# A change to a kernel

A Trainium2 kernel in raw Bass. Each change is traced through the code before it is run; then its result is given, and at the end why.

## The inputs

From the reference program:

~~~python
kernel_name = 'mk_gnn_resnorm_d1_gnn_r8_608c05'
~~~

The reference program's inputs, by name, type and shape:

~~~text
x: float32 [6250, 256]
src: int32 [200000]
dst: int32 [200000]
L0_gnn_W_gc: float32 [256, 256]
L0_gnn_b_gc: float32 [256]
L0_gnn_W_res: float32 [256, 256]
L0_gnn_b_res: float32 [256]
L0_gnn_Wg: float32 [256, 64]
L0_gnn_bg: float32 [64]
L0_gnn_w1: float32 [64, 256, 512]
L0_gnn_b1: float32 [64, 512]
L0_gnn_w2: float32 [64, 512, 256]
L0_gnn_b2: float32 [64, 256]
L0_gnn_gamma: float32 [256]
L0_gnn_beta: float32 [256]
~~~

## The kernel

This version passes the check below. Parts that the changes do not touch are left out, as marked.

~~~python
import concourse.bass as bass
from concourse import mybir
from contextlib import ExitStack
F32 = mybir.dt.float32
BF16 = mybir.dt.bfloat16
I32 = mybir.dt.int32
U32 = mybir.dt.uint32
I16 = mybir.dt.int16
ALU = mybir.AluOpType
ACT = mybir.ActivationFunctionType
AX = mybir.AxisListType
P = 128
N, D, EDGES = 6250, 256, 200000
H, EX, TOPK, CAP = 512, 64, 2, 1024
BN_EPS = LN_EPS = 1e-5
NT = -(-N // P)
LAST = N - (NT - 1) * P
NPAD = NT * P
EB = -(-EDGES // (P * P))
EFULL = EDGES // P
ETAIL = EDGES - EFULL * P
CPG = 8
COLS = EB * P
GCOLS = COLS // CPG
RING = 6
HOTS = 2
GROUPS = -(-EDGES // (P * CPG))
STEPS = -(-GROUPS // RING)
LASTQ = GROUPS - (STEPS - 1) * RING
LASTJ = -(-EDGES // P) - (GROUPS - 1) * CPG
HB = 32
HQ = 2
SLOTCH = CAP // P
SC = EX * SLOTCH
MAIN = 3
TG = 7
NB = NT // TG
PAD_SRC = NPAD - 1
PAD_DST = 50 * P
UNUSED = 1.0e6
DVE_NORMS = 4
DK, HK = D // P, H // P
LO = P
HI = NPAD // LO
HBATCH = -(-(-(-EDGES // P)) // HB)
def graph_moe_kernel(nc, x, src, dst, W_gc, b_gc, W_res, b_res, Wg, bg, w1, b1, w2, b2, gamma, beta, out):
    ctx = ExitStack()
    with ctx:
        def sb(name, shape, dt=F32):
            return ctx.enter_context(nc.sbuf_tensor(name, shape, dt))
        def sem(name):
            return ctx.enter_context(nc.semaphore(name))
        table = nc.dram_tensor("table", (NPAD, D), F32, kind="Internal").ap()
        nodes = nc.dram_tensor("nodes", (NPAD, D), F32, kind="Internal").ap()
        y2 = nc.dram_tensor("y2", (TOPK * NPAD, D), F32, kind="Internal").ap()
# ... lines 56 to 71 left out
        acc_flat = acc[:, :, :].rearrange("p t d -> p (t d)")
        raw_src = acc_flat[:, 0:COLS].bitcast(I32).rearrange("p (b e) -> p b e", e=P)
        raw_dst = acc_flat[:, COLS:2 * COLS].bitcast(I32).rearrange("p (b e) -> p b e", e=P)
        srcT = sb("srcT", [P, COLS])
        dstT = sb("dstT", [P, COLS])
        high0 = RING // 2 * CPG * (D + 1)
        stage = sb("stage", [P, high0 + CPG * P])
        ring_low = sb("ring", [P, RING // 2, CPG, D + 1])
        ring_high = stage[:, 0:high0].rearrange("p (q j r) -> p q j r", q=RING // 2, j=CPG)
        ring_idx = sb("ring_idx", [P, RING, CPG], I32)
        hot_low = sb("hot", [P, CPG, P])
        hot = (hot_low[:, :, :], stage[:, high0:high0 + CPG * P].rearrange("p (j d) -> p j d", j=CPG))
        slots = sb("slots", [P, 2, SC], I32)
        hotx = slots[:, :, :].rearrange("p a s -> p (a s)").bitcast(F32).rearrange("p (j d) -> p j d", j=CPG)
        loT = hot_low[:, :, :].rearrange("p j d -> p (j d)")[:, 0:COLS // 2].bitcast(BF16)
        hiT = slots[:, 0:2, :].rearrange("p a s -> p (a s)").bitcast(F32)[:, 0:COLS // 2].bitcast(BF16)
        dstx = sb("dstx", [P, CPG])
        dstq = sb("dstq", [P, HOTS, CPG])
        neg_tile = sb("neg_tile", [P, NT])
        neg_base = sb("neg_base", [P, GCOLS])
        mnmx = sb("mnmx", [P, 2, EB])
        rng_f = sb("rng_f", [EB, 2, P // CPG])
        rng_i = sb("rng_i", [EB, 2, P // CPG], I32)
        rng = sb("rng", [1, 2, GCOLS])
        code = sb("code", [1, GCOLS], I32)
        deg = sb("deg", [P, NT])
        rs = sb("rs", [P, NT])
        tmp = sb("tmp", [P, NT])
        mS = sb("mS", [P, D])
        xS = sb("xS", [P, D])
        tS = sb("tS", [P, 4, P])
        yS = sb("yS", [P, D])
        ytS = sb("ytS", [P, DK, P])
        lg = sb("lg", [P, EX])
        v8 = sb("v8", [P, 8])
        i8 = sb("i8", [P, 8], U32)
        i8f = sb("i8f", [P, TOPK])
        pick = sb("pick", [P, TOPK, EX], BF16)
        picked = sb("picked", [P, EX], BF16)
        taken = sb("taken", [P, EX], BF16)
        tri = sb("tri", [P, P], BF16)
        ones_b = sb("ones_b", [P, P], BF16)
        junk = sb("junk", [P, TOPK, EX], BF16)
        rk = sb("rk", [P, TOPK])
        rki = sb("rki", [P, 3, TOPK], I32)
        rkf = sb("rkf", [P, 2, TOPK])
        qs = sb("qs", [P, TOPK])
# ... lines 119 to 128 left out
        nch_f = sb("nch_f", [1, EX])
        nch_i = sb("nch_i", [1, EX], I32)
        b1r = sel[0:EX, :, :].rearrange("p k s -> p (k s)").bitcast(F32)
        b1T = sb("b1T", [P, HK, EX])
# ... lines 133 to 140 left out
        def piece(n):
            taken_to[0] += n
            return arena[:, taken_to[0] - n:taken_to[0]]
        xg_pair = piece(2 * MAIN * D).rearrange("p (b k d) -> p b k d", b=2, k=MAIN)
        x30 = 4 * DK * H + 2 * D
        xg = [xg_pair[:, 0, :, :], xg_pair[:, 1, :, :],
              stage[:, x30:x30 + MAIN * D].rearrange("p (k d) -> p k d", k=MAIN)]
        AHEAD = len(xg)
# ... lines 149 to 156 left out
        outx = mS
        mean, var, vroot, scale = xS, yS, tS[:, 0:DK, :].rearrange("p c r -> p (c r)"), tS[:, DK:2 * DK, :].rearrange("p c r -> p (c r)")
        xtra_idx = sb("xtra_idx", [P, 2], I32)
        stats = srcT[:, 0:TG * 6].rearrange("p (t s) -> p t s", s=6)
        mv = srcT[:, TG * 6:TG * 6 + 2 * NT].rearrange("p (t s) -> p t s", s=2)
        banks = [ctx.enter_context(nc.psum_tensor(f"bank{i}", [P, 512], F32)) for i in range(8)]
# ... lines 163 to 167 left out
        GB = TG * D
        s0 = 3 * GB
        SFX = 656
        sfx = stage[0:1, s0:s0 + 2 * SFX].rearrange("o (a g) -> o a g", a=2)
        code_f = stage[0:1, s0 + 2 * SFX:s0 + 2 * SFX + GCOLS]
        sfx_one = code[:, :].bitcast(F32)
        scaled = [home[:, b * GB:(b + 1) * GB].rearrange("p (t d) -> p t d", t=TG)
                  for home in (stage, ring_flat) for b in range(3)]
        SCALED = len(scaled)
        ini = sem("ini")
        const_p = sem("const_p")
        const_d = sem("const_d")
        src_loaded, dst_loaded, x_loaded, w_loaded = sem("src_loaded"), sem("dst_loaded"), sem("x_loaded"), sem("w_loaded")
        srch_f, dst_f = sem("srch_f"), sem("dst_f")
        tr_done, tr_copied = sem("tr_done"), sem("tr_copied")
        hots_ready, hist_mm = sem("hots_ready"), sem("hist_mm")
        mm_tr, mm_red, mm_row, nb_done = sem("mm_tr"), sem("mm_red"), sem("mm_row"), sem("nb_done")
        deg_ready, deg_sqrt, rs_ready = sem("deg_ready"), sem("deg_sqrt"), sem("rs_ready")
        h_ready = sem("h_ready")
        ha_ready, table_first, table_rest = sem("ha_ready"), sem("table_first"), sem("table_rest")
        acc_zero, numbers_ready = sem("acc_zero"), sem("numbers_ready")
        code_ready = sem("code_ready")
        idx_ready = sem("idx_ready")
        gath = [sem(f"gath{q}") for q in range(RING)]
        hot_ready, group_mm, acc_added = sem("hot_ready"), sem("group_mm"), sem("acc_added")
        high_ones = sem("high_ones")
        hotx_ready, groupx_mm = sem("hotx_ready"), sem("groupx_mm")
        nd_recip, nd_root = sem("nd_recip"), sem("nd_root")
        nd_deg, nd_sqrt, nd_in, nd_tr, nd_t = sem("nd_deg"), sem("nd_sqrt"), sem("nd_in"), sem("nd_tr"), sem("nd_t")
        nd_proj, nd_y, nd_yst, nd_ytr, nd_yt, nd_logit = (sem("nd_proj"), sem("nd_y"), sem("nd_yst"), sem("nd_ytr"),
                                                          sem("nd_yt"), sem("nd_logit"))
        nd_pick, nd_rank, nd_sel, nd_slot = sem("nd_pick"), sem("nd_rank"), sem("nd_sel"), sem("nd_slot")
        y2_zeroed = sem("y2_zeroed")
        nd_stored = sem("nd_stored")
        slots_mm, tokens_clear, slots_ready = sem("slots_mm"), sem("tokens_clear"), sem("slots_ready")
        tables_done, gb_in, gap_ready, exp_ready = sem("tables_done"), sem("gb_in"), sem("gap_ready"), sem("exp_ready")
        b1_t = sem("b1_t")
        w1_in, w2_in, b2_in = ([sem(f"{w}_in{par}") for par in range(2)] for w in ("w1", "w2", "b2"))
        gathered = [[sem(f"gathered{b}{k}") for k in range(MAIN)] for b in range(AHEAD)]
        scattered = [[sem(f"scattered{par}{k}") for k in range(MAIN)] for par in range(2)]
        tokens_t, tokens_s, w1_free = sem("tokens_t"), sem("tokens_s"), sem("w1_free")
# ... lines 209 to 213 left out
        xtra_l1, xtra_h, xtra_l2, xtra_out, xtra_scattered = (sem("xtra_l1"), sem("xtra_h"), sem("xtra_l2"), sem("xtra_out"),
                                                              sem("xtra_scattered"))
        xtra_all, pool_starts, act_starts = sem("xtra_all"), sem("pool_starts"), sem("act_starts")
        y2_in = [sem("y2_in0"), sem("y2_in1")]
        combined, mean_mm, centered, squared, sq_used, var_mm = (sem("combined"), sem("mean_mm"), sem("centered"),
                                                                 sem("squared"), sem("sq_used"), sem("var_mm"))
        var_ready, var_sqrt, lnvar_ready, lnvar_sqrt = sem("var_ready"), sem("var_sqrt"), sem("lnvar_ready"), sem("lnvar_sqrt")
        roots_ready, normed_d = sem("roots_ready"), sem("normed_d")
        normed, stored = sem("normed"), sem("stored")
        def nth(e, par):
            return e // 2 if isinstance(e, int) else (e - par) // 2
        def landed(e, par):
            return nth(e, par) * 16 + 16
        def prior_scatter(e, par):
            return nth(e, par) * 16
        def out_bank(k):
            return banks[6 + k % 2][:, 0:D]
        def ring(q):
            return ring_low[:, q, :, :] if q < RING // 2 else ring_high[:, q - RING // 2, :, :]
        iota_ps = banks[5][:, 3 * P:4 * P]
        block = ctx.enter_context(nc.Block())
        T_BANKS = (4, 5, 6, 7)
        NTR = -(-EB // 4)
        LISTS = 3
        def group_code(eng, g):
            return eng.value_load(code[0:1, bass.ds(g, 1)], min_val=0, max_val=(1 << 24) - 1)
        def field(eng, c, k):
            return nc.s_assert_within(eng.snap((c >> (6 * k)) & 63), 0, NT if k > 1 else NT - 1,
                                      skip_runtime_bounds_check_because="the tables hold tiles below NT")
        def a_tile(t):
            return nc.s_assert_within(t, 0, NT - 1, skip_runtime_bounds_check_because="the codes hold tiles below NT")
        DEPTH = 3
        def ticks_of_group(eng, c, tick):
            before = field(eng, c, 2)
            now = field(eng, c, 3)
            with eng.If(now > before):
                i = a_tile(before)
                def behind(k, stage):
                    with eng.If(i > k - 1):
                        stage(nc.s_assert_within(i - k, 0, NT - 1 - k,
                                                 skip_runtime_bounds_check_because="the branch holds it above zero"))
                tick(i, behind)
        def last_ticks(eng, tick):
            i = field(eng, group_code(eng, GROUPS - 1), 3)
            with eng.If(i < NT):
                with eng.Fori(i, NT) as t:
                    t = a_tile(t)
                    def behind(k, stage):
                        with eng.If(t > k - 1):
                            stage(nc.s_assert_within(t - k, 0, NT - 1 - k,
                                                     skip_runtime_bounds_check_because="the branch holds it above zero"))
                    tick(t, behind)
            for t in range(NT, NT + DEPTH):
                def behind(k, stage):
                    if t - k < NT:
                        stage(t - k)
                tick(None, behind)
        def inv_sqrt(dve, r, s, d):
            dve.reciprocal(r, s)
            dve.drain()
            dve.tensor_tensor(s, r, r, ALU.mult)
            dve.drain()
            dve.tensor_tensor(s, s, d, ALU.mult)
            dve.drain()
            dve.tensor_scalar(s, s, -0.5, 1.5, ALU.mult, ALU.add)
            dve.drain()
            dve.tensor_tensor(r, r, s, ALU.mult)
        @block.sync
        def _(sp):
            sp.wait_ge(ini, 1)
            for raw, edges, loaded in ((raw_src, src, src_loaded), (raw_dst, dst, dst_loaded)):
                nb = EB - 1
                sp.dma_start(raw[:, 0:nb, :], edges[0:nb * P * P].rearrange("(b r e) -> r b e", r=P, e=P)).then_inc(loaded, 16)
# ... lines 287 to 297 left out
            sp.dma_start(b1r[:, :], b1).then_inc(w_loaded, 16)
            y2v = y2.rearrange("(p r) d -> p (r d)", p=P)
            with sp.Fori(0, TOPK * NPAD // P // 2) as i:
                sp.dma_start(y2v[:, bass.ds(i * (2 * D), 2 * D)], zeros[:, :]).then_inc(y2_zeroed, 16)
            for g in range(NB):
                sp.wait_ge((h_ready, ha_ready)[g % 2], g // 2 + 1)
                tv = table[g * TG * P:(g + 1) * TG * P, :].rearrange("(t p) r -> p t r", p=P)
                sp.dma_start(tv, scaled[g % SCALED]).then_inc(table_rest if g else table_first, 16)
            def weights(e, par, first):
                if not first:
                    sp.wait_ge(w1_free, e - 1)
                sp.dma_start(w1s[:, par, :, :], w1[bass.ds(e, 1), :, :].rearrange("o (k p) h -> p (o k) h", p=P)).then_inc(w1_in[par], 16)
                if not first:
                    for k in range(MAIN):
                        sp.wait_ge(l2_done[k], e - 1)
                    sp.wait_ge(out_ready, MAIN * e - MAIN + 1)
                sp.dma_start(w2s[:, par, :, :], w2[bass.ds(e, 1), :, :].rearrange("o (j p) d -> p (o j) d", p=P)).then_inc(w2_in[par], 16)
                sp.dma_start(b2s[:, par, :], b2[bass.ds(e, 1), :].rearrange("o d -> (o d)").partition_broadcast(P)).then_inc(b2_in[par], 16)
            sp.wait_ge(slots_mm, 1)
            weights(0, 0, True)
            weights(1, 1, True)
            sp.wait_ge(tables_done, 1)
            sp.dma_start(gb[:, 0, :], gamma.partition_broadcast(P)).then_inc(gb_in, 16)
            sp.dma_start(gb[:, 1, :], beta.partition_broadcast(P)).then_inc(gb_in, 16)
            with sp.Fori(1, EX // 2) as i:
                weights(i * 2, 0, False)
                weights(i * 2 + 1, 1, False)
            for par in range(2):
                for k in range(MAIN):
                    sp.wait_ge(scattered[par][k], 16 * EX // 2)
            sp.wait_ge(xtra_all, 1)
            for k in range(MAIN):
                sp.wait_ge(l2_done[k], EX)
            sp.wait_ge(out_ready, MAIN * EX + 1)
            y2t = y2.rearrange("(k t p) d -> p k t d", k=TOPK, p=P)
            for g in range(NB):
                if g >= 2:
                    sp.wait_ge(combined, g - 1)
                for k in range(TOPK):
                    sp.dma_start(ybuf[:, g % 2, k, :, :], y2t[:, k, g * TG:(g + 1) * TG, :]).then_inc(y2_in[g % 2], 16)
            for g in range(NB):
                sp.wait_ge(normed, g + 1)
                if g == NB - 1:
                    sp.wait_ge(normed_d, 1)
                full = TG if g < NB - 1 else TG - 1
                r = g * TG * P
                sp.dma_start(out[r:r + full * P, :].rearrange("(t p) d -> p t d", p=P), acc[:, g * TG:g * TG + full, 0:D]).then_inc(stored, 16)
            sp.dma_start(out[(NT - 1) * P:N, :], acc[0:LAST, NT - 1, 0:D]).then_inc(stored, 16)
            sp.wait_ge(stored, 16 * (NB + 1))
        @block.gpsimd
        def _(pool):
# ... lines 349 to 361 left out
            pool.reg_mov(node_reg, N - 1)
            pool.reg_mov(row_reg, TOPK * NPAD - 1)
            last_node, last_row = node_reg, row_reg
            def start():
                pool.sem_inc(pool_starts, 1)
            pool.wait_ge(table_first, 16)
            pool.wait_ge(table_rest, 16 * (NB - 1))
            pool.memset(ring_low[:, :, :, D:D + 1], 1.0).then_inc(const_p, 1)
            pool.wait_ge(const_p, 7)
            def gather(it, first, final=False):
                for q in range(LASTQ if final else RING):
                    if first and q == RING // 2:
                        pool.wait_ge(code_ready, 1)
                        pool.memset(ring_high[:, :, :, D:D + 1], 1.0).then_inc(high_ones, 1)
                    pool.wait_ge(idx_ready, it * RING + (q + 1))
                    if not first:
                        pool.wait_ge(acc_added, it * RING + (q - RING + 1))
                    start()
                    for j in range(LASTJ if final and q == LASTQ - 1 else CPG):
                        pool.indirect_dma_start(
                            out=ring(q)[:, j, 0:D], out_offset=None, in_=table[:, :],
                            in_offset=bass.IndirectOffsetOnAxis(ap=ring_idx[:, q, j:j + 1], axis=0)).then_inc(gath[q], 16)
            gather(0, True)
            with pool.Fori(1, STEPS - 1) as it:
                gather(it, False)
            gather(STEPS - 1, False, True)
            pool.wait_ge(y2_zeroed, 16 * (TOPK * NPAD // P // 2))
            pool.wait_ge(acc_added, GROUPS)
            pool.memset(xg_pair[:, :, :, :], 0.0).then_inc(tokens_clear, 1)
            pool.memset(xg[2], 0.0).then_inc(tokens_clear, 1)
            pool.memset(xgx[:, :], 0.0).then_inc(tokens_clear, 1)
            pool.wait_ge(tokens_clear, 3)
            pool.wait_ge(nd_stored, 16 * NT + 16)
            pool.wait_ge(slots_ready, 1)
            def load_slots(e):
                if e >= AHEAD:
                    pool.wait_ge(tokens_t, e - AHEAD + 1)
                    start()
                for k in range(MAIN):
                    col = e * SLOTCH + k
                    pool.indirect_dma_start(
                        out=xg[e % AHEAD][:, k, :], out_offset=None, in_=nodes[:, :],
                        in_offset=bass.IndirectOffsetOnAxis(ap=gidx[:, col:col + 1], axis=0),
                        bounds_check=last_node, oob_is_err=False).then_inc(gathered[e % AHEAD][k], 16)
            def store_slots(e, par):
                for k in range(MAIN):
                    col = e * SLOTCH + k
                    pool.wait_ge(out_ready, e * MAIN + (k + 2))
                    start()
                    pool.indirect_dma_start(
                        out=y2[:, :], out_offset=bass.IndirectOffsetOnAxis(ap=sidx[:, col:col + 1], axis=0),
                        in_=outs[:, par, k, :], in_offset=None,
                        bounds_check=last_row, oob_is_err=False).then_inc(scattered[par][k], 16)
            nextra = pool.alloc_register("pool_nextra")
            pool.reg_mov(nextra, 0)
            def extra_chunks(e, nch):
                with pool.If(nch > MAIN):
                    with pool.Fori(MAIN, nch) as k:
                        col = nc.s_assert_within(k + e * SLOTCH, 0, SC - 1,
                                                 skip_runtime_bounds_check_because="no expert has more than SLOTCH chunks")
                        pool.reg_add(nextra, nextra, 1)
                        n = pool.snap(nextra, min_val=1, max_val=EX * SLOTCH)
                        pool.tensor_copy(xtra_idx[:, 0:1], gidx[:, bass.ds(col, 1)])
                        pool.tensor_copy(xtra_idx[:, 1:2], sidx[:, bass.ds(col, 1)]).then_inc(xtra_copied, 1)
                        pool.wait_ge(xtra_copied, n)
                        start()
                        pool.indirect_dma_start(
                            out=xgx[:, :], out_offset=None, in_=nodes[:, :],
                            in_offset=bass.IndirectOffsetOnAxis(ap=xtra_idx[:, 0:1], axis=0),
                            bounds_check=last_node, oob_is_err=False).then_inc(xtra_gathered, 16)
# ... lines 432 to 439 left out
            def chunks_of(e):
                return pool.value_load(nch_i[0:1, e:e + 1], min_val=1, max_val=SLOTCH)
            for e in range(AHEAD):
                load_slots(e)
            pool.wait_ge(tables_done, 1)
            for e in range(EX):
# ... lines 446 to 448 left out
                store_slots(e, e % 2)
            pool.sem_inc(xtra_all, 1)
        @block.scalar
        def _(act):
            act.wait_ge(const_p, 2)
            act.activation(iota_n, iota_b[:, :].unsqueeze(2).to_broadcast([P, LO, HB]), ACT.Copy).then_inc(numbers_ready, 1)
            n = 0
            for which in range(LISTS):
                target = (loT, hiT, dstT)[which]
                for c in range(NTR):
                    w = min(4, EB - 4 * c) * P
                    act.wait_ge(tr_done, n + 1)
                    act.activation(target[:, c * 512:c * 512 + w], banks[T_BANKS[n % 4]][:, 0:w], ACT.Copy).then_inc(tr_copied, 1)
                    n += 1
            act.wait_ge(srch_f, 2)
            act.wait_ge(dst_f, 1)
            for t in range(0, NT, TG):
                act.activation(acc[:, t:t + TG, :], zeros[:, 0:D + 1].unsqueeze(1).to_broadcast([P, TG, D + 1]),
                               ACT.Copy).then_inc(acc_zero, 1)
            act.wait_ge(deg_ready, 1)
            act.activation(tmp[:, :], deg[:, :], ACT.Sqrt).then_inc(deg_sqrt, 1)
            act.sem_inc(nd_stored, 16)
            act.sem_inc(nd_yst, 1)
            act.wait_ge(x_loaded, 32)
            act.wait_ge(rs_ready, 1)
            for g in range(1, NB, 2):
                for t in range(TG):
                    tile = g * TG + t
                    last = act.activation(scaled[g][:, t, :], xs[:, tile, :], ACT.Identity, scale=rs[:, tile:tile + 1])
                last.then_inc(ha_ready, 1)
            act.wait_ge(mm_red, 1)
            act.dma_start(rng[0:1, 0, :], rng_f[:, 0, :]).then_inc(mm_row, 16)
            act.dma_start(rng[0:1, 1, :], rng_f[:, 1, :]).then_inc(mm_row, 16)
            act.wait_ge(b1_t, 1)
            act.activation(b1T[:, :, :], banks[3][:, 0:HK * EX], ACT.Copy)
            act.drain()
            def indices(it, q, first):
                if not first:
                    act.wait_ge(gath[q], it * (16 * CPG))
                act.activation(ring_idx[:, q, :], srcT[:, bass.ds((it * RING + q) * CPG, CPG)], ACT.Copy).then_inc(idx_ready, 1)
            def tick(i, behind, sums=GROUPS):
                if i is not None:
                    act.activation(xS[:, :], xs[:, bass.ds(i, 1), :], ACT.Copy)
                    act.wait_ge(acc_added, sums)
                    act.activation(mS[:, :], acc[:, bass.ds(i, 1), 0:D], ACT.Copy).then_inc(nd_in, 1)
                    act.wait_ge(nd_deg, i + 1)
                    act.activation(tmp[:, bass.ds(i, 1)], deg[:, bass.ds(i, 1)], ACT.Sqrt).then_inc(nd_sqrt, 1)
                if i is not None:
                    act.wait_ge(nd_tr, i + 1)
                    act.activation(tS[:, :, :], banks[3][:, :], ACT.Copy).then_inc(nd_t, 1)
                def transposed_y(t):
                    act.wait_ge(nd_ytr, t + 1)
                    act.activation(ytS[:, :, :], banks[5][:, 0:D], ACT.Copy).then_inc(nd_yt, 1)
                behind(1, transposed_y)
                def keep_y(t):
                    act.wait_ge(nd_y, t + 1)
                    act.dma_start(nodes[bass.ds(t * P, P), :], yS[:, :]).then_inc(nd_stored, 16)
                    act.activation(acc[:, bass.ds(t, 1), 0:D], yS[:, :], ACT.Copy).then_inc(nd_yst, 1)
                behind(1, keep_y)
                if i is not None:
                    r, d, s = rs[:, bass.ds(i, 1)], deg[:, bass.ds(i, 1)], tmp[:, bass.ds(i, 1)]
                    act.wait_ge(nd_recip, i + 1)
                    act.activation(s, r, ACT.Square)
                    act.drain()
                    act.activation(s, s, ACT.Identity, scale=d)
                    act.drain()
                    act.activation(s, s, ACT.Copy, scale=-0.5, bias=1.5)
                    act.drain()
                    act.activation(r, s, ACT.Identity, scale=r).then_inc(nd_root, 1)
            def group_ticks(g):
                ticks_of_group(act, group_code(act, g), lambda i, behind: tick(i, behind, g + 1))
            LEAD = RING
            for q in range(LEAD):
                indices(0, q, True)
            act.wait_ge(code_ready, 1)
            def step(it, first):
                for q in range(RING):
                    ahead = q + LEAD
                    indices(it + ahead // RING, ahead % RING, first and ahead < RING)
                    group_ticks(it * RING + q)
            step(0, True)
            with act.Fori(1, STEPS - 1) as it:
                step(it, False)
            it = STEPS - 1
            for q in range(LASTQ):
                group_ticks(it * RING + q)
            last_ticks(act, tick)
            act.wait_ge(gap_ready, 1)
            act.activation(gate[:, :, 1], gate[:, :, 1], ACT.Exp).then_inc(exp_ready, 1)
            nextra = act.alloc_register("act_nextra")
            act.reg_mov(nextra, 0)
            def expert(e, first):
                act.drain()
                act.activation(b1e[:, :], b1T[:, :, bass.ds(e, 1)], ACT.Copy)
                act.drain()
                nch = act.value_load(nch_i[0:1, bass.ds(e, 1)], min_val=1, max_val=SLOTCH)
                def hidden(k):
                    for j in range(HK):
                        last = act.activation(h1[:, k, j, :], banks[2 + k][:, j * P:(j + 1) * P], ACT.Gelu,
                                              bias=b1e[:, j:j + 1])
                    last.then_inc(h1_ready[k], 1)
                for k in range(MAIN):
                    act.wait_ge(l1_done[k], e + 1)
                    if not first:
                        act.wait_ge(l2_done[k], e)
                    if k == 0:
                        hidden(k)
                    else:
                        act.sem_inc(act_starts, 1)
                        with act.If(nch > k):
                            hidden(k)
                        with act.Else():
                            act.sem_inc(h1_ready[k], 1)
                with act.If(nch > MAIN):
                    with act.Fori(MAIN, nch) as k:
                        act.reg_add(nextra, nextra, 1)
                        n = act.snap(nextra, min_val=1, max_val=EX * SLOTCH)
                        act.wait_ge(xtra_l1, n)
                        for j in range(HK):
# ... lines 568 to 570 left out
            expert(0, True)
            with act.Fori(1, EX) as e:
                expert(e, False)
            for g in range(NB):
                act.wait_ge(centered, g + 1)
                if g >= 2:
# ... lines 577 to 580 left out
            def normalise(g):
                act.wait_ge(roots_ready, g + 1)
                for t in range(TG if g < NB - 1 else TG - DVE_NORMS):
                    tile = g * TG + t
                    last = act.activation(acc[:, tile, 0:D], acc[:, tile, 0:D], ACT.Identity, bias=deg[:, tile:tile + 1],
                                          scale=rs[:, tile:tile + 1])
                last.then_inc(normed, 1)
# ... lines 588 to 594 left out
        def _(dve):
# ... lines 596 to 630 left out
            dve.wait_ge(numbers_ready, 1)
            def hist(i, first, n=HQ):
                for q in range(n):
                    if not first:
                        dve.wait_ge(hist_mm, i * HQ + (q - HQ + 1))
                    cols = bass.ds((i * HQ + q) * HB, HB)
                    dve.tensor_tensor(lo_hot[:, q, :, :], iota_n[:, 0:LO, :],
                                      loT[:, cols].unsqueeze(1).to_broadcast([P, LO, HB]), ALU.is_equal)
                    dve.tensor_tensor(hi_hot[:, q, :, :], iota_n[:, 0:HI, :],
                                      hiT[:, cols].unsqueeze(1).to_broadcast([P, HI, HB]),
                                      ALU.is_equal).then_inc(hots_ready, 1)
# ... lines 642 to 652 left out
            def scale_nodes(g):
                if g >= SCALED:
                    dve.wait_ge(table_first, 16)
                for t in range(TG):
                    tile = g * TG + t
                    last = dve.tensor_scalar(scaled[g % SCALED][:, t, :], xs[:, tile, :], rs[:, tile:tile + 1], None, ALU.mult)
                last.then_inc(h_ready, 1)
# ... lines 660 to 670 left out
            dve.drain()
            dve.tensor_scalar(rng_f[:, :, :], rng_i[:, :, :], float(NT - 1), None, ALU.min).then_inc(mm_red, 1)
            dve.memset(sfx[:, :, :], float(NT))
            dve.memset(sfx_one[:, :], 1.0)
# ... lines 675 to 694 left out
            dve.drain()
            dve.tensor_copy(code[:, :], code_f[:, :]).then_inc(code_ready, 1)
            dve.wait_ge(nb_done, 1)
            dve.tensor_scalar(neg_base[:, :], banks[1][:, 0:GCOLS], -float(P), None, ALU.mult)
            dve.wait_ge(acc_zero, NB)
            dve.wait_ge(w_loaded, 16 * 7)
            dve.tensor_tensor(bias[:, :], bias[:, :], yS[:, :], ALU.add)
# ... lines 702 to 705 left out
            dve.reg_mov(extra, 0)
            def one_hots(it, q, first=False):
                g = it * HOTS + q
                if not first:
                    dve.wait_ge(group_mm, g + 1)
                dve.tensor_scalar(dstq[:, q, :], dstT[:, bass.ds(g * CPG, CPG)], neg_base[:, bass.ds(g, 1)], None, ALU.add)
                dve.drain()
                dve.tensor_tensor(hot[q], iota_ps.unsqueeze(1).to_broadcast([P, CPG, P]),
                                  dstq[:, q, :].unsqueeze(2).to_broadcast([P, CPG, P]), ALU.is_equal).then_inc(hot_ready, 1)
            def extras(g, c, later):
                first_tile, last_tile = field(dve, c, 0), field(dve, c, 1)
                def rows_of(t):
                    dve.drain()
                    dve.tensor_scalar(dstx[:, :], dstT[:, bass.ds(g * CPG, CPG)], neg_tile[:, bass.ds(t, 1)], None, ALU.add)
                    dve.drain()
                    dve.tensor_tensor(hotx[:, :, :], iota_ps.unsqueeze(1).to_broadcast([P, CPG, P]),
                                      dstx[:, :].unsqueeze(2).to_broadcast([P, CPG, P]), ALU.is_equal).then_inc(hotx_ready, 1)
                def sum_of(t):
                    dve.reg_add(extra, extra, 1)
                    n = dve.snap(extra, min_val=1, max_val=GROUPS * NT)
                    dve.wait_ge(groupx_mm, n)
                    dve.tensor_tensor(acc[:, bass.ds(t, 1), :], acc[:, bass.ds(t, 1), :], banks[2][:, 0:D + 1], ALU.add)
# ... lines 728 to 744 left out
                def project(t):
                    r = rs[:, bass.ds(t, 1)]
                    dve.wait_ge(nd_root, t + 1)
                    dve.wait_ge(nd_proj, t + 1)
                    dve.wait_ge(nd_stored, t * 16 + 16)
                    dve.wait_ge(nd_yst, t + 1)
                    dve.tensor_tensor(yS[:, :], banks[4][:, D:2 * D], bias[:, :], ALU.add)
                    dve.drain()
                    dve.scalar_tensor_tensor(yS[:, :], banks[4][:, 0:D], r, yS[:, :], ALU.mult, ALU.add).then_inc(nd_y, 1)
# ... lines 754 to 806 left out
            dve.sem_inc(nd_sel, DEPTH)
            def pair(it, final=False):
                for q in range(HOTS):
                    g = it * HOTS + q
                    def later(q=q):
                        if q + 1 < HOTS:
                            one_hots(it, q + 1)
                        elif not final:
                            one_hots(it + 1, 0)
# ... lines 816 to 819 left out
                    dve.tensor_tensor(acc[:, bass.ds(first_tile, 1), :], acc[:, bass.ds(first_tile, 1), :],
                                      banks[q][:, 0:D + 1], ALU.add).then_inc(acc_added, 1)
                    ticks_of_group(dve, c, tick)
            with dve.Fori(0, GROUPS // HOTS - 1) as it:
# ... lines 824 to 865 left out
            def to_sbuf(e):
                dve.wait_ge(tokens_t, e + 1)
                dve.tensor_copy(xgT[:, 0:2, :, :], banks[0][:, :])
                dve.tensor_copy(xgT[:, 2, :, :], banks[1][:, 0:D]).then_inc(tokens_s, 1)
            nextra = dve.alloc_register("dve_nextra")
            dve.reg_mov(nextra, 0)
            def extra_chunks(e, par, nch):
                with dve.If(nch > MAIN):
                    with dve.Fori(MAIN, nch) as k:
                        dve.reg_add(nextra, nextra, 1)
                        n = dve.snap(nextra, min_val=1, max_val=EX * SLOTCH)
                        dve.wait_ge(xtra_t, n)
                        dve.tensor_copy(xgTx[:, :, :], banks[1][:, D:2 * D]).then_inc(xtra_s, 1)
                        dve.wait_ge(b2_in[par], landed(e, par))
                        dve.wait_ge(xtra_l2, n)
                        dve.tensor_tensor(outx[:, :], banks[6][:, 0:D], b2s[:, par, :], ALU.add).then_inc(xtra_out, 1)
            def expert(e, par, first, final=False):
                nch = dve.value_load(nch_i[0:1, bass.ds(e, 1)], min_val=1, max_val=SLOTCH)
                extra_chunks(e, par, nch)
                if not final:
                    to_sbuf(e + 1)
                dve.wait_ge(b2_in[par], landed(e, par))
                for k in range(MAIN):
                    dve.wait_ge(l2_done[k], e + 1)
                    if not first:
                        dve.wait_ge(scattered[par][k], prior_scatter(e, par))
                    dve.tensor_tensor(outs[:, par, k, :], out_bank(k), b2s[:, par, :], ALU.add).then_inc(out_ready, 1)
            def add_beta(g):
                xv = xs[:, bass.ds(g * TG, TG), :]
                dve.tensor_tensor(xv, xv, gb[:, 1, :].unsqueeze(1).to_broadcast([P, TG, D]), ALU.add)
# ... lines 896 to 934 left out
            def group_roots(g):
                v, root = deg[:, g * TG:(g + 1) * TG], rs[:, g * TG:(g + 1) * TG]
                dve.wait_ge(lnvar_sqrt, g + 1)
                inv_sqrt(dve, root, tmp[:, g * TG:(g + 1) * TG], v)
                dve.drain()
                dve.scalar_tensor_tensor(v, mv[:, g * TG:(g + 1) * TG, 0], -1.0, root, ALU.mult, ALU.mult).then_inc(roots_ready, 1)
# ... lines 941 to 963 left out
        def _(pe):
# ... lines 965 to 984 left out
            last.then_inc(mm_tr, 1)
            def hist(i, first, n=HQ, final=False):
                for q in range(n):
                    pe.wait_ge(hots_ready, i * HQ + (q + 1))
                    for c in range(HB):
                        last = pe.matmul(banks[0][:, 0:HI], lo_hot[:, q, :, c], hi_hot[:, q, :, c],
                                         start=first and q == 0 and c == 0, stop=final and q == n - 1 and c == HB - 1,
                                         skip_group_check=True)
                    last.then_inc(hist_mm, 1)
# ... lines 994 to 997 left out
            pe.wait_ge(mm_row, 32)
            pe.matmul(banks[1][:, 0:GCOLS], ones[0:1, :], rng[0:1, 0, :], start=True, stop=True).then_inc(nb_done, 1)
            pe.wait_ge(code_ready, 1)
            extra = pe.alloc_register("pe_extra")
            pe.reg_mov(extra, 0)
            def multiply(bank, hots, q, done, n):
                for j in range(n):
                    last = pe.matmul(bank[:, 0:D + 1], hots[:, j, :], ring(q)[:, j, :], start=j == 0, stop=j == n - 1)
                last.then_inc(done, 1)
            def tick(i, behind):
                def slots(t):
                    pe.wait_ge(nd_sel, t + (DEPTH + 1))
                    closing = isinstance(t, int) and t == NT - 1
                    for k in range(TOPK):
                        for a in range(2):
                            last = pe.matmul(banks[6 + a][:, :], lo1[:, k, a, :], sel[:, k, :], start=False,
                                             stop=closing and k == TOPK - 1, skip_group_check=True)
                    last.then_inc(nd_slot, 1)
                behind(3, slots)
                if i is not None:
                    pe.wait_ge(nd_in, i + 1)
                    for k in range(2 * DK):
                        last = pe.transpose(banks[3][:, k * P:(k + 1) * P], (mS if k < DK else xS)[:, (k % DK) * P:(k % DK + 1) * P],
                                            ident[:, :])
                    last.then_inc(nd_tr, 1)
                def places(t):
                    pe.wait_ge(nd_pick, t + (DEPTH + 1))
                    pe.matmul(banks[2][:, 5 * EX:6 * EX], tri[:, :], picked[:, :], start=True, stop=False)
                    pe.matmul(banks[2][:, 5 * EX:6 * EX], ones_b[:, :], taken[:, :], start=False, stop=True).then_inc(nd_rank, 1)
                behind(2, places)
                def transpose_y(t):
                    pe.wait_ge(nd_y, t + 1)
                    for k in range(DK):
                        last = pe.transpose(banks[5][:, k * P:(k + 1) * P], yS[:, k * P:(k + 1) * P], ident[:, :])
                    last.then_inc(nd_ytr, 1)
                behind(1, transpose_y)
                if i is not None:
                    pe.wait_ge(nd_t, i + 1)
                    for a in range(2):
                        for k in range(DK):
                            last = pe.matmul(banks[4][:, a * D:(a + 1) * D], tS[:, a * DK + k, :], (wgc, wres)[a][:, k, :],
                                             start=k == 0, stop=k == DK - 1)
                    last.then_inc(nd_proj, 1)
                def logits(t):
                    pe.wait_ge(nd_yt, t + 1)
                    for k in range(DK):
                        last = pe.matmul(banks[5][:, D:D + EX], ytS[:, k, :], wg[:, k, :], start=k == 0, stop=k == DK - 1)
                    last.then_inc(nd_logit, 1)
                behind(1, logits)
            pe.sem_inc(group_mm, HOTS)
            pe.sem_inc(nd_rank, DEPTH)
            pe.sem_inc(nd_slot, DEPTH + 1)
            pe.sem_inc(out_ready, 1)
            pe.wait_ge(w_loaded, 16 * 7)
            for j in range(HK):
                last = pe.transpose(banks[3][:, j * EX:(j + 1) * EX], b1r[:, j * P:(j + 1) * P], ident[0:EX, 0:EX])
            last.then_inc(b1_t, 1)
            zb = zeros[:, :].bitcast(BF16)
            pe.wait_ge(tr_copied, LISTS * NTR)
            for a in range(2):
                pe.matmul(banks[6 + a][:, :], zb[:, 0:P], zb[:, 0:SC], start=True, stop=False, skip_group_check=True)
            def step(it, first, final=False):
                for q in range(LASTQ if final else RING):
                    g = it * RING + q
                    c = group_code(pe, g)
                    first_tile, last_tile = field(pe, c, 0), field(pe, c, 1)
                    n = LASTJ if final and q == LASTQ - 1 else CPG
                    pe.wait_ge(gath[q], it * (16 * CPG) + 16 * n)
                    if first and q == RING // 2:
                        pe.wait_ge(high_ones, 1)
                    pe.wait_ge(hot_ready, g + 1)
                    if not (first and q < 2):
                        pe.wait_ge(acc_added, g - 1)
                    multiply(banks[q % 2], hot[q % HOTS], q, group_mm, n)
                    with pe.If(last_tile > first_tile):
                        with pe.Fori(first_tile + 1, last_tile + 1) as t:
                            pe.reg_add(extra, extra, 1)
                            seen = pe.snap(extra, min_val=1, max_val=GROUPS * NT)
                            pe.wait_ge(hotx_ready, seen)
                            multiply(banks[2], hotx, q, groupx_mm, n)
                    ticks_of_group(pe, c, tick)
            step(0, True)
            with pe.Fori(1, STEPS - 1) as it:
                step(it, False)
            step(STEPS - 1, False, True)
            last_ticks(pe, tick)
            pe.matmul(banks[5][:, 2 * P:2 * P + EX], ones_b[:, :], taken[:, :], start=True, stop=True).then_inc(slots_mm, 1)
            nextra = pe.alloc_register("pe_nextra")
            pe.reg_mov(nextra, 0)
            ROUND = 2 * AHEAD
            def transpose_tokens(i, j, lead=False):
                b = j % AHEAD
                for k in range(MAIN):
                    pe.wait_ge(gathered[b][k], i * (16 * 2) + (j // AHEAD * 16 + 16))
                    for c in range(DK):
                        last = pe.transpose(banks[k // 2][:, (k % 2) * D + c * P:(k % 2) * D + (c + 1) * P],
                                            xg[b][:, k, c * P:(c + 1) * P], ident[:, :])
                        if k == 0 and c == 0 and not lead:
                            last.then_inc(w1_free, 1)
                last.then_inc(tokens_t, 1)
            def first_layer(bank, par, xt, done):
                for j in range(HK):
                    for c in range(DK):
                        last = pe.matmul(bank[:, j * P:(j + 1) * P], w1s[:, par, c, j * P:(j + 1) * P], xt[:, c, :],
                                         start=c == 0, stop=c == DK - 1)
                last.then_inc(done, 1)
            def second_layer(dst, par, h, *done):
                for j in range(HK):
                    last = pe.matmul(dst, h[:, j, :], w2s[:, par, j, :], start=j == 0, stop=j == HK - 1)
                return last
            def expert(i, j, final=False):
                e, par = i * ROUND + j, j % 2
                nch = pe.value_load(nch_i[0:1, bass.ds(e, 1)], min_val=1, max_val=SLOTCH)
                pe.wait_ge(w1_in[par], landed(e, par))
                pe.wait_ge(tokens_s, e + 1)
                for k in range(MAIN):
                    if k == 0:
                        first_layer(banks[2 + k], par, xgT[:, k, :, :], l1_done[k])
                    else:
                        with pe.If(nch > k):
                            first_layer(banks[2 + k], par, xgT[:, k, :, :], l1_done[k])
# ... lines 1119 to 1174 left out
_INS = ['x', 'src', 'dst', 'L0_gnn_W_gc', 'L0_gnn_b_gc', 'L0_gnn_W_res', 'L0_gnn_b_res', 'L0_gnn_Wg', 'L0_gnn_bg',
        'L0_gnn_w1', 'L0_gnn_b1', 'L0_gnn_w2', 'L0_gnn_b2', 'L0_gnn_gamma', 'L0_gnn_beta']
_OUTS = [((6250, 256), 'float32')]
def kernel(**inputs):
# ... lines 1179 to 1184 left out
    for name in _INS:
        a = _np.ascontiguousarray(inputs[name])
        arrays[f"in_{name}_dram"] = a
        args.append(nc.dram_tensor(f"in_{name}_dram", a.shape, _mybir.dt.from_np(a.dtype), kind="ExternalInput").ap())
    for i, (shape, dtype) in enumerate(_OUTS):
        dt = _mybir.dt.from_np(_np.dtype(dtype))
        args.append(nc.dram_tensor(f"out_{i}_dram", shape, dt, kind="ExternalOutput").ap())
# ... lines 1192 to 1195 left out
~~~

## The check

Each version is built for the chip and then run in the instruction-level simulator with its race detector on. The run must end, and the outputs must be finite and agree with the reference within bounds. A version can fail by a data race, a semaphore race, a deadlock, NaN or inf, wrong values, a read of memory that it has not written, or a refusal by the build. The simulator fills memory that was never written with NaN and refuses most reads of bytes that still belong to an earlier tile.

## Change 1, to the kernel above

~~~diff
--- before.py
+++ after.py
@@ -5,6 +5,7 @@
 BF16 = mybir.dt.bfloat16
 I32 = mybir.dt.int32
 U32 = mybir.dt.uint32
+U8 = mybir.dt.uint8
 I16 = mybir.dt.int16
 ALU = mybir.AluOpType
 ACT = mybir.ActivationFunctionType
@@ -32,6 +33,10 @@
 HQ = 2
 SLOTCH = CAP // P
 SC = EX * SLOTCH
+ROW_Q = RING - 1
+BLOCK = 32
+ROW_BYTES = 4 * D
+PLACE_Q = 1
 MAIN = 3
 TG = 7
 NB = NT // TG
@@ -94,6 +99,11 @@
         rng_i = sb("rng_i", [EB, 2, P // CPG], I32)
         rng = sb("rng", [1, 2, GCOLS])
         code = sb("code", [1, GCOLS], I32)
+        row_list = rng[0:1, 0, 0:P].bitcast(I32)
+        row_off = sb("row_off", [1, 2, P], I32)
+        row_buf = sb("row_buf", [P, 2, D])
+        row_bytes = row_buf[:, :, :].bitcast(U8)
+        table_bytes = table.rearrange("n d -> (n d)").bitcast(U8)
         deg = sb("deg", [P, NT])
         rs = sb("rs", [P, NT])
         tmp = sb("tmp", [P, NT])
@@ -187,6 +197,8 @@
         ha_ready, table_first, table_rest = sem("ha_ready"), sem("table_first"), sem("table_rest")
         acc_zero, numbers_ready = sem("acc_zero"), sem("numbers_ready")
         code_ready = sem("code_ready")
+        listed, offsets_ready, sp_starts = sem("listed"), sem("offsets_ready"), sem("sp_starts")
+        sp_rows, rows_there, rows_placed = sem("sp_rows"), sem("rows_there"), sem("rows_placed")
         idx_ready = sem("idx_ready")
         gath = [sem(f"gath{q}") for q in range(RING)]
         hot_ready, group_mm, acc_added = sem("hot_ready"), sem("group_mm"), sem("acc_added")
@@ -230,6 +242,10 @@
             return banks[6 + k % 2][:, 0:D]
         def ring(q):
             return ring_low[:, q, :, :] if q < RING // 2 else ring_high[:, q - RING // 2, :, :]
+        def pool_chunks(q, final):
+            if final:
+                return LASTJ if q == LASTQ - 1 else CPG
+            return CPG - 1 if q == ROW_Q else CPG
         iota_ps = banks[5][:, 3 * P:4 * P]
         block = ctx.enter_context(nc.Block())
         T_BANKS = (4, 5, 6, 7)
@@ -313,6 +329,40 @@
                     sp.wait_ge(out_ready, MAIN * e - MAIN + 1)
                 sp.dma_start(w2s[:, par, :, :], w2[bass.ds(e, 1), :, :].rearrange("o (j p) d -> p (o j) d", p=P)).then_inc(w2_in[par], 16)
                 sp.dma_start(b2s[:, par, :], b2[bass.ds(e, 1), :].rearrange("o d -> (o d)").partition_broadcast(P)).then_inc(b2_in[par], 16)
+            def list_rows(it):
+                at = it * (RING * CPG * P) + (ROW_Q * CPG + CPG - 1) * P
+                sp.dma_start(row_list, src[bass.ds(at, P)].rearrange("(o e) -> o e", o=1)).then_inc(listed, 16)
+            def fetch_rows(it, par, final=False):
+                sp.wait_ge(offsets_ready, it + 1)
+                sp.sem_inc(sp_starts, 1)
+                if not final:
+                    list_rows(it + 1)
+                for b in range(P // BLOCK):
+                    _, offsets = nc.values_load_multi_w_load_instructions(
+                        row_off[0:1, par, b * BLOCK:(b + 1) * BLOCK], engines=[mybir.EngineType.SP], min_val=0,
+                        max_val=(N - 1) * ROW_BYTES, skip_runtime_bounds_check_because="the list of sources holds nodes")
+                    for r, offset in enumerate(offsets):
+                        p = b * BLOCK + r
+                        sp.dma_start(row_bytes[p:p + 1, par, :], table_bytes[bass.ds(offset, ROW_BYTES)].rearrange("(o e) -> o e", o=1)
+                                     ).then_inc(sp_rows, 16)
+                sp.wait_ge(sp_rows, it * (16 * P) + 16 * P)
+                sp.sem_inc(rows_there, 1)
+            sp.wait_ge(code_ready, 1)
+            sp.wait_ge(nb_done, 1)
+            list_rows(0)
+            sp.wait_ge(table_first, 16)
+            sp.wait_ge(table_rest, 16 * (NB - 1))
+            fetch_rows(0, 0)
+            fetch_rows(1, 1)
+            with sp.Fori(1, (STEPS - 1) // 2 - 1) as i:
+                for par in range(2):
+                    it = i * 2 + par
+                    sp.wait_ge(rows_placed, it - 1)
+                    sp.sem_inc(sp_starts, 1)
+                    fetch_rows(it, par)
+            for par in range(2):
+                sp.wait_ge(rows_placed, STEPS - 4 + par)
+                fetch_rows(STEPS - 3 + par, par, par == 1)
             sp.wait_ge(slots_mm, 1)
             weights(0, 0, True)
             weights(1, 1, True)
@@ -377,7 +427,7 @@
                     if not first:
                         pool.wait_ge(acc_added, it * RING + (q - RING + 1))
                     start()
-                    for j in range(LASTJ if final and q == LASTQ - 1 else CPG):
+                    for j in range(pool_chunks(q, final)):
                         pool.indirect_dma_start(
                             out=ring(q)[:, j, 0:D], out_offset=None, in_=table[:, :],
                             in_offset=bass.IndirectOffsetOnAxis(ap=ring_idx[:, q, j:j + 1], axis=0)).then_inc(gath[q], 16)
@@ -484,7 +534,7 @@
             act.drain()
             def indices(it, q, first):
                 if not first:
-                    act.wait_ge(gath[q], it * (16 * CPG))
+                    act.wait_ge(gath[q], it * (16 * pool_chunks(q, False)))
                 act.activation(ring_idx[:, q, :], srcT[:, bass.ds((it * RING + q) * CPG, CPG)], ACT.Copy).then_inc(idx_ready, 1)
             def tick(i, behind, sums=GROUPS):
                 if i is not None:
@@ -521,14 +571,36 @@
             for q in range(LEAD):
                 indices(0, q, True)
             act.wait_ge(code_ready, 1)
-            def step(it, first):
+            def offsets(r, par):
+                act.wait_ge(listed, r * 16 + 16)
+                act.sem_inc(act_starts, 1)
+                act.activation(row_off[0:1, par, :] if isinstance(par, int) else row_off[0:1, bass.ds(par, 1), :], row_list,
+                               ACT.Copy, scale=float(ROW_BYTES)).then_inc(offsets_ready, 1)
+            def place_rows(it, par, first):
+                if not first:
+                    act.wait_ge(acc_added, it * RING)
+                act.wait_ge(rows_there, it + 1)
+                act.sem_inc(act_starts, 1)
+                act.activation(ring(ROW_Q)[:, CPG - 1, 0:D], row_buf[:, bass.ds(par, 1), :], ACT.Copy).then_inc(rows_placed, 1)
+            def step(it, first, more=True):
+                par = 0 if first else nc.s_assert_within(act.snap(it & 1), 0, 1,
+                                                         skip_runtime_bounds_check_because="it is a parity")
                 for q in range(RING):
                     ahead = q + LEAD
                     indices(it + ahead // RING, ahead % RING, first and ahead < RING)
                     group_ticks(it * RING + q)
+                    if first and q == 0:
+                        offsets(1, 1)
+                    if q == (ROW_Q - 1 if first else PLACE_Q):
+                        place_rows(it, par, first)
+                        if more:
+                            offsets(it + 2, par)
+            offsets(0, 0)
             step(0, True)
-            with act.Fori(1, STEPS - 1) as it:
+            with act.Fori(1, STEPS - 3) as it:
                 step(it, False)
+            with act.Fori(STEPS - 3, STEPS - 1) as it:
+                step(it, False, False)
             it = STEPS - 1
             for q in range(LASTQ):
                 group_ticks(it * RING + q)
@@ -1062,7 +1134,9 @@
                     c = group_code(pe, g)
                     first_tile, last_tile = field(pe, c, 0), field(pe, c, 1)
                     n = LASTJ if final and q == LASTQ - 1 else CPG
-                    pe.wait_ge(gath[q], it * (16 * CPG) + 16 * n)
+                    pe.wait_ge(gath[q], it * (16 * pool_chunks(q, False)) + 16 * pool_chunks(q, final))
+                    if q == ROW_Q and not final:
+                        pe.wait_ge(rows_placed, it + 1)
                     if first and q == RING // 2:
                         pe.wait_ge(high_ones, 1)
                     pe.wait_ge(hot_ready, g + 1)
~~~

### Trace

1. Hunks in order.
 - New `U8`, `ROW_Q = 5`, `BLOCK = 32`, `ROW_BYTES = 1024`, `PLACE_Q = 1`.
 - New `row_list` (a view of `rng[0:1, 0, 0:128]`), `row_off`, `row_buf`, `row_bytes`, `table_bytes`.
 - Six semaphores: `listed`, `offsets_ready`, `sp_starts`, `sp_rows`, `rows_there`, `rows_placed`.
 - `pool_chunks`: 7 for slot 5 of a non-final step, otherwise as before.
 - SP: `list_rows`, `fetch_rows` and their loop, before `slots_mm`.
 - Pool: the gather's trip count.
 - ACT: the `gath` threshold in `indices`, then `offsets`, `place_rows`, and the step loop split in two.
 - PE: the new `gath` threshold and a wait on `rows_placed`.

2. Constants. EDGES = 200000 gives GROUPS = 196, STEPS = 33, LASTQ = 4, LASTJ = 1563 − 1560 = 3. Steps 0..31 are full and step 32 has slots 0..3. Slot 5 therefore occurs 32 times, for it = 0..31, and never in the final step.

3. Does SP make exactly 32 fetches? Two come before the loop (0, 1). `sp.Fori(1, (STEPS - 1) // 2 - 1)` is i = 1..14, giving it = 2..29. The tail gives 30 and 31, the last with `final`. Lists are 0, then it+1 from each non-final fetch, so 0..31. On ACT, `offsets(0, 0)`, `offsets(1, 1)`, then it+2 from it = 0 and from `act.Fori(1, STEPS - 3)`, it = 1..29, so 2..31. The second loop, it = 30 and 31, places without offsets. `place_rows` runs for 0..31. All four counts are 32.

4. Is the moved chunk the right one? `raw_src` holds edge b·16384 + r·128 + e at row r, block b, lane e. Transposed, column b·128 + r at partition e is edge column·128 + e. Slot 5, chunk 7 of step `it` is column it·48 + 47, starting at edge it·6144 + 6016. `at` is exactly that. For it = 31 it is 196480, ending at 196608, inside 200000. The producer of `srcT` is partly left out, but `ring_idx` copies it directly as the table row. Byte offset = node·1024, at most 6249·1024 = 6398976, below 2^24, so ACT's fp32 multiply is exact. The end lies inside the 6272-row table.

5. Who else uses `rng`? ACT's DMAs write it (`mm_row`), PE reads it for `nb_done`, and DVE's code computation, partly left out, comes before `code_ready`. SP waits for both `code_ready` and `nb_done` before `list_rows(0)`. Later lists overwrite `row_list` only after `sp.wait_ge(offsets_ready, it + 1)`, incremented on completion by the activation that read it. In the other direction, `act.wait_ge(listed, r * 16 + 16)` with r = 0 needs 16; list 1 cannot be issued before that activation ends. The Trainium skill's DMA page warns that two DMAs in flight on one semaphore can fill each other's count; here only one list is ever in flight. Closed.

6. `sp_rows` does carry 128 DMAs at once. Its wait is for it·2048 + 2048, the sum of every DMA issued so far, so it cannot be met by part of them: at it = 0 it is 2048, at it = 31 it is 65536. Does a value of 65536 fit the semaphore and the wait's immediate? The Trainium skill does not say how wide either is. Its 65,535 limit concerns descriptors per engine of one DMA, and each row DMA here is a single 1024-byte run. This stays a residual doubt, not a finding.

7. `row_buf` reuse. `fetch_rows(2, 0)` waits `rows_placed >= 1`, so place 0 has read half 0. A middle trip, it = 17, waits 16, so place 15 is done. The tail waits STEPS − 4 = 29 for it = 30 and 30 for it = 31. ACT reads after `rows_there >= it + 1`, which SP raises after all rows landed. All 128 partitions are written, since p = b·32 + r covers 0..127.

8. `row_off` reuse. `offsets(it + 2, par)` overwrites half `par` right after `place_rows(it)`, whose `rows_there` wait follows SP's register loads of that half. For `offsets(1, 1)` the half is unused. ACT's `par` is `it & 1`, matching SP's `it = i * 2 + par`. Closed by `act.wait_ge(rows_there, it + 1)`.

9. Ring destination. Slot 5, chunk 7 is stage columns 5911..6166 plus the ones column 6167. Columns 5376..6687 held `sfx`, then `code_f` followed; the scaled blocks end at 5376. ACT has waited `code_ready` before `step(0, True)`, and `rows_there` implies `table_first` and `table_rest`. Hot buffer 1 begins at 6168. Pool's memset touches column D only, and PE still waits `high_ones` in the first step. The old reader in later steps is group 6·it − 1; `act.wait_ge(acc_added, it * RING)` covers it: at it = 1, count 6 means group 5 was added. Closed.

10. `gath` counts. Slot 5 receives 7·16 = 112 per step. PE waits it·112 + 112; ACT's `indices(it, 5, ...)` waits it·112. `indices(32, 5)` at step 31 waits 3584 = 32·112, the exact total. Slot 3 in the final step: 32·128 + 48, matching LASTJ = 3. PE reads chunk 7 only after `rows_placed >= it + 1`.

11. Can the ring of waits lock? First step: ACT issues offsets 0, its ticks for group 0, then needs list 1, which SP issues after offsets 0 and the table stores. SP fetches 0 and raises `rows_there`; ACT places 0 at q = 4, before anything needs group 5: `group_ticks(4)` waits at most `acc_added >= 5`. Offsets 2 needs list 2, which SP issues in fetch 1 once offsets 1 exists, and that was done at q = 0. In step 1 the place comes at q = 1 and needs `acc_added >= 6`; group 5 needs place 0 and its seven gathers, all earlier. Then offsets 3 needs list 3, issued in fetch 2, which needs place 0 and offsets 2: both earlier. At step 31 place needs fetch 31, which needs offsets 31 (step 29) and place 29. Tick bodies are partly left out, but the ACT ticks needed for those additions precede the place. No cycle appears.

12. Operands. Activation from `row_buf[:, bass.ds(par, 1), :]` to a `[P, D]` slice has the form already used with `xs[:, bass.ds(i, 1), :]`. Both sides are SBUF. The row DMAs use U8 on both sides, so no cast is asked of an SP queue, which the Trainium skill's DMA page reserves to GpSimd. Partition comes from dim 0. Growth is 1024 + 2048 bytes per partition; the total cannot be formed. The block load keeps 32 offsets live on SP; register capacity and recycling are not shown.

13. Weighing: no ordering, count or index fault appears. The riskiest new access is ACT's write into ring slot 5, closed by `acc_added >= it * RING` and, on the PE side, by `rows_placed >= it + 1`. Residual doubts are the builder's 32 SP registers and the semaphore value 65536. The forecast is that it passes.

Verdict before the run: it passes the check (chance of passing: 73 in 100).

### Result

The version passed the check. It also gave the right result on a Trainium2 chip.

## Why change 1 passed

A near version failed with a semaphore race:

~~~text
SemaphoreRace: Activation (I-7465) waits for semaphore $130 rows_there >= 2048, which can be met by SP (I-167) (incremented it to 16), SP (I-168) (incremented it to 32), SP (I-169) (incremented it to 48), SP (I-170) (incremented it to 64), SP (I-171) (incremented it to 80), SP (I-172) (incremented it to 96), SP (I-173) (incremented it to 112), SP (I-174) (incremented it to 128), SP (I-175) (incremented it to 144), SP (I-176) (incremented it to 160), SP (I-177) (incremented it to 176), SP (I-178) (incremented it to 192), SP (I-179) (incremented it to 208), SP (I-180) (incremented it to 224), SP (I-181) (incremented it to 240), SP (I-182) (incremented it to 256), SP (I-183) (incremented it to  [cut]
~~~

From that version to this one:

~~~diff
--- before.py
+++ after.py
@@ -199,5 +199,5 @@
         code_ready = sem("code_ready")
         listed, offsets_ready, sp_starts = sem("listed"), sem("offsets_ready"), sem("sp_starts")
-        rows_there, rows_placed = sem("rows_there"), sem("rows_placed")
+        sp_rows, rows_there, rows_placed = sem("sp_rows"), sem("rows_there"), sem("rows_placed")
         idx_ready = sem("idx_ready")
         gath = [sem(f"gath{q}") for q in range(RING)]
@@ -345,5 +345,7 @@
                         p = b * BLOCK + r
                         sp.dma_start(row_bytes[p:p + 1, par, :], table_bytes[bass.ds(offset, ROW_BYTES)].rearrange("(o e) -> o e", o=1)
-                                     ).then_inc(rows_there, 16)
+                                     ).then_inc(sp_rows, 16)
+                sp.wait_ge(sp_rows, it * (16 * P) + 16 * P)
+                sp.sem_inc(rows_there, 1)
             sp.wait_ge(code_ready, 1)
             sp.wait_ge(nb_done, 1)
@@ -578,5 +580,5 @@
                 if not first:
                     act.wait_ge(acc_added, it * RING)
-                act.wait_ge(rows_there, it * (16 * P) + 16 * P)
+                act.wait_ge(rows_there, it + 1)
                 act.sem_inc(act_starts, 1)
                 act.activation(ring(ROW_Q)[:, CPG - 1, 0:D], row_buf[:, bass.ds(par, 1), :], ACT.Copy).then_inc(rows_placed, 1)
~~~

The easiest place to break is the count of the row DMAs. `fetch_rows(0, 0)` and `fetch_rows(1, 1)` follow each other with no wait on `rows_placed`, and each issues 128 row DMAs at 16 apiece, 2048 per fetch.

In the near version those DMAs incremented `rows_there` and ACT waited for `rows_there >= 2048` itself. Nothing made SP wait for fetch 0 to land, so fetch 1's DMAs could be in flight on the same semaphore, 256 in all, up to 4096. The wait could then pass on a mixture while rows of fetch 0 were missing. The message reports such a wait; its printed list breaks off early, so that it goes on to fetch 1's DMAs is likely, not shown.

In this version the DMAs increment `sp_rows`, and SP itself runs `sp.wait_ge(sp_rows, it * (16 * P) + 16 * P)` before any row DMA of the next fetch. Each wait therefore equals everything issued on `sp_rows` so far, and only the full set meets it. Then `sp.sem_inc(rows_there, 1)` gives ACT a count of one per fetch, from one place in order, for `act.wait_ge(rows_there, it + 1)`.

The rule is the skill's DMA page: DMAs in flight that share a semaphore can fill each other's count.

The trace in hindsight. Step 6 decided it: the `sp_rows` wait equals the sum of all DMAs issued, so a part cannot meet it; step 7 adds that `rows_there` is raised after all rows landed. The closing step ranked ACT's ring write as riskiest, where the near version broke at the row count instead. The result settles the doubts of steps 6 and 12: the final wait at 65536 and the 32 offsets on SP were accepted by the build, the simulator and the chip. Steps 4, 5 and 11 rested partly on left-out lines (the making of `srcT`, the code computation, the tick bodies), as the trace said.

To carry over. When a change puts many DMAs of successive rounds on one semaphore, check that the next round's increments are ordered after all those of the round before, as when the issuing engine waits for a round's full total before issuing the next round, or after the wait that counts that round.
